# A change to a kernel

A Trainium2 kernel in raw Bass for eight cores. Each change is traced through the code before it is run; then its result is given, and at the end why.

## The inputs

From the reference program:

~~~python
kernel_name = 'mk_sandwich_d1_jaxref_1024_27425e'
def setup_inputs(seed: int = 0):
    np.random.seed(seed)
    _w = jnp.asarray
    def _L0_attn_setup():
        import jax, jax.numpy as jnp
        import numpy as np
        NUM_HEADS = 16
        WINDOW = 256
        def _sliding_window_attn(x, wq, wk, wv, wo):
            B, S, D = x.shape
            H, W = (NUM_HEADS, WINDOW)
            Dh = D // H
            nb = S // W
            def proj(w):
                y = (x @ w.T).reshape(B, nb, W, H, Dh)
                return y.transpose(0, 3, 1, 2, 4)
            q = proj(wq)
            k = proj(wk)
            v = proj(wv)
            zpad = jnp.zeros((B, H, 1, W, Dh), dtype=x.dtype)
            kpad = jnp.concatenate([zpad, k], axis=2)
            vpad = jnp.concatenate([zpad, v], axis=2)
            k2 = jnp.concatenate([kpad[:, :, :-1], kpad[:, :, 1:]], axis=3)
            v2 = jnp.concatenate([vpad[:, :, :-1], vpad[:, :, 1:]], axis=3)
            scores = jnp.einsum('bhjqd,bhjkd->bhjqk', q, k2) / jnp.sqrt(jnp.asarray(Dh, dtype=x.dtype))
            qi = jnp.arange(W)[:, None]
            ki = jnp.arange(2 * W)[None, :]
            band = (ki >= qi + 1) & (ki <= qi + W)
            kpos_ok = (jnp.arange(nb)[:, None, None] - 1) * W + ki[None] >= 0
            mask = band[None] & kpos_ok
            neg = jnp.finfo(scores.dtype).min
            scores = jnp.where(mask[None, None], scores, neg)
            attn = jax.nn.softmax(scores, axis=-1)
            out = jnp.einsum('bhjqk,bhjkd->bhjqd', attn, v2)
            out = out.transpose(0, 2, 3, 1, 4).reshape(B, S, D)
            return out @ wo.T
        key = jax.random.key(seed)
        k1, k2, k3, k4, k5 = jax.random.split(key, 5)
        B, S, D = (2, 4096, 1024)
        scale = 0.02
        return {'x': jax.random.normal(k1, (B, S, D), dtype=jnp.float32), 'wq': jax.random.normal(k2, (D, D), dtype=jnp.float32) * scale, 'wk': jax.random.normal(k3, (D, D), dtype=jnp.float32) * scale, 'wv': jax.random.normal(k4, (D, D), dtype=jnp.float32) * scale, 'wo': jax.random.normal(k5, (D, D), dtype=jnp.float32) * scale}
    _L0_attn_in = _L0_attn_setup()
    def _L0_ffn_setup():
        import jax, jax.numpy as jnp
        import numpy as np
        INPUT_SIZE = 1024
        OUTPUT_SIZE = 1024
        key = jax.random.key(seed)
        kx, kt, kp, ktn, kpn = jax.random.split(key, 5)
        x = jax.random.normal(kx, (8, 2048, INPUT_SIZE), dtype=jnp.float32)
        theta = jax.random.normal(kt, (INPUT_SIZE, OUTPUT_SIZE), dtype=jnp.float32) * 0.02
        phi = jax.random.normal(kp, (INPUT_SIZE, OUTPUT_SIZE), dtype=jnp.float32) * 0.02
        theta_noise = jax.random.normal(ktn, (INPUT_SIZE, OUTPUT_SIZE), dtype=jnp.float32) * 0.01
        phi_noise = jax.random.normal(kpn, (INPUT_SIZE, OUTPUT_SIZE), dtype=jnp.float32) * 0.01
        return {'x': x, 'theta': theta, 'phi': phi, 'theta_noise': theta_noise, 'phi_noise': phi_noise}
    _L0_ffn_in = _L0_ffn_setup()
    _d = {
        "L0_attn_x": _L0_attn_in["x"],
        "L0_attn_wq": _L0_attn_in["wq"],
        "L0_attn_wk": _L0_attn_in["wk"],
        "L0_attn_wv": _L0_attn_in["wv"],
        "L0_attn_wo": _L0_attn_in["wo"],
        "L0_ffn_theta": _L0_ffn_in["theta"],
        "L0_ffn_phi": _L0_ffn_in["phi"],
        "L0_ffn_theta_noise": _L0_ffn_in["theta_noise"],
        "L0_ffn_phi_noise": _L0_ffn_in["phi_noise"],
    }
    _x0 = _d["L0_attn_x"]
    _d["L0_attn_x"] = jax.random.normal(jax.random.fold_in(jax.random.key(seed), 1), (16, 2048, 1024), dtype=_x0.dtype)
    del _x0
    return _d
~~~

## The kernel

This version passes the check below. Parts that the changes do not touch are left out, as marked.

~~~python
import contextlib
import numpy as np
import concourse.bass as bass
import concourse.mybir as mybir
from concourse.bass_utils import run_bass_kernel_spmd
F32 = mybir.dt.float32
BF16 = mybir.dt.bfloat16
AF = mybir.ActivationFunctionType
ALU = mybir.AluOpType
AX = mybir.AxisListType
D = 1024
DH = 64
W = 256
KC = 8
HP = 8
NBLK = 8
SEQS = 2
NB = SEQS * NBLK
# ... lines 19 to 22 left out
LN_X, LN_O, LN_M = 24, 64, (104, 144)
K_, Q_, V_, O_ = range(4)
T1, T3, T2, T4 = range(4)
class Signal:
# ... lines 27 to 29 left out
    def tick(self, *key):
        self.value += 1
        self.counts[self.name, key] = self.value
        return self.sem, 1
    def land(self, *key):
        self.value += 16
        self.counts[self.name, key] = self.value
        return self.sem, 16
    def at(self, *key):
        return self, self.counts.get((self.name, key), 1) if self.draft else self.counts[self.name, key]
# ... lines 40 to 44 left out
    def wait_ge(self, *events):
        for signal, value in events:
            if value > self.past.get(signal.name, 0):
                self.past[signal.name] = value
                self.e.wait_ge(signal.sem, value)
def tiles(g, qs):
    return range(2 - qs, 3) if g % NBLK == 0 else range(3)
def work_order():
    out = []
    turn = {"d": 0, "s": 0, "banks": DB, "staged": True}
    later = []
# ... lines 56 to 60 left out
    def emit(stage, *a):
        if stage == "kq":
            g, m, which, half = a
            if half == 0:
                held["kq"] = dense_bank()
            out.append((stage, *a, held["kq"]))
        elif stage == "v":
            if a[2] == 0:
                held["v"] = (dense_bank(), dense_bank())
            out.append((stage, *a, held["v"]))
        elif stage == "o":
            g, tt, nh, third = a
            if third == 0:
# ... lines 74 to 80 stand in the diff
                held["f"] = dense_bank()
            out.append((stage, *a, held["f"]))
            if third == 2 and r == 1:
                root(b, tt, nh, nh == 1)
        elif stage == "scores":
            banks = [SB[(turn["s"] + e2) % 4] for e2 in range(2)]
            turn["s"] += 2
            out.append((stage, *a, banks))
        elif stage in ("p1", "p2", "p7"):
            out.append((stage, *a, dense_bank()))
            if stage == "p2" and a[1] == 1:
                root(a[0], 0, 0, False)
        else:
            out.append((stage, *a))
            if stage == "p5" and a[1] == 1:
                root(a[0], 1, 1, False)
            elif stage == "p4" and a[1] == 1:
                root(a[0], 1, 0, True)
            elif stage == "p3" and a[1] == 1:
                root(a[0], 0, 1, True)
# ... lines 101 to 111 left out
        for _ in range(min(n, len(steps))):
# ... lines 113 to 186 left out
    for g in range(NB):
        last = g == NB - 1
        for s in range(HP):
# ... lines 190 to 208 left out
            def nxt(stage, *a):
                if s < 7:
                    emit(stage, g, s + 1, *a)
                elif not last:
                    emit(stage, g + 1, 0, *a)
            def go(n):
                if later:
                    part(later.pop(0))
                run(dense, n)
            per = {4: [1, 1, 1, 1, 0], 5: [1, 1, 1, 1, 1], 6: [1, 1, 1, 1, 2],
                   7: [1, 2, 1, 1, 2]}.get(len(dense), [2, 2, 2, 2, 2])
            if len(dense) == 4 and s in (2, 3, 4, 5, 6):
                per = [1, 1, 1, 0, 1]
            nxt("scores", 0)
            go(per[0])
            nxt("scores", 1)
# ... lines 225 to 242 stand in the diff
                chunks = range((g - 1) * 16 // (NB - 2), min(g * 16 // (NB - 2), 16))
                for i in chunks:
                    later += trig_chunk(i)
                done = 5 if len(chunks) < 2 else 6
            if s == done:
                drain(later)
                emit("r_load", g)
            if s == (2 if last else done):
                later += x_norm(g + 2)
            if s == 7 and g == NB - 2:
# ... lines 253 to 255 left out
            if s == 6 and last:
                drain(later)
# ... lines 258 to 266 left out
    rows = rows_parts(2)
# ... lines 268 to 285 left out
    for b in range(2, NB):
        emit("res_load", b)
        rows = rows_parts(b + 1) if b + 1 < NB else []
# ... lines 289 to 294 left out
    drain(later)
    return out
def build(counts, draft):
    T = NB * W
    nc = bass.Bass("TRN2", target_bir_lowering=False, dynamic_dma_scratch_size=1024)
    x_d = nc.dram_tensor("x", [T, D], F32, kind="ExternalInput").ap()
    y_d = nc.dram_tensor("y", [T, D], F32, kind="ExternalOutput").ap()
    w_d = [nc.dram_tensor(n, [D, D], F32, kind="ExternalInput").ap() for n in ["wkT", "wqT", "wvT", "woT"]]
    tr_d = [[nc.dram_tensor(n, [D, D], F32, kind="ExternalInput").ap() for n in p]
# ... lines 304 to 307 left out
    x2_d = nc.dram_tensor("x2", [T, D], F32).ap()
    trig_d = nc.dram_tensor("trig", [2, 2, 128, KC * D], BF16).ap()
    sums_d = nc.dram_tensor("sums", [2, 2, 128, 8192], BF16).ap()
    with contextlib.ExitStack() as ctx:
        E = ctx.enter_context
        wreg = [E(nc.sbuf_tensor(f"wreg{i}", [128, 16384], BF16)) for i in range(4)]
        x_sb = E(nc.sbuf_tensor("x_sb", [128, 2048], F32))
        xth = E(nc.sbuf_tensor("xth", [128, 2048], BF16))
        xtl = E(nc.sbuf_tensor("xtl", [128, 2048], BF16))
# ... lines 317 to 327 stand in the diff
        cst = E(nc.sbuf_tensor("cst_s", [128, 8], F32))
        stats = E(nc.sbuf_tensor("stats", [128, 180], F32))
        bank = [E(nc.psum_tensor(f"pb{i}", [128, 512], F32)) for i in range(8)]
        def signal(name):
            return Signal(E(nc.semaphore(name)), name, counts, draft)
# ... lines 333 to 335 left out
        d_x, d_xt, d_trig, d_res, d_p = (signals(n, 2) for n in ["d_x", "d_xt", "d_trig", "d_res", "d_p"])
        d_y, d_sums = signals("d_y", 2), signals("d_sums", 2)
        d_wa, d_wb, d_turn = signals("d_wa", 6), signals("d_wb", 4), signals("d_turn", 4)
        pe_xt, pe_kq, pe_v, pe_o, pe_score, pe_av, pe_f, pe_prod = (
            signal(n) for n in ["pe_xt", "pe_kq", "pe_v", "pe_o", "pe_score", "pe_av", "pe_f", "pe_prod"])
        ve_own, ve_var, ve_xn, ve_xlo, ve_xtl, ve_wlo, ve_v, ve_top, ve_rec, ve_plo, ve_kq = (
            signal(n) for n in ["ve_own", "ve_var", "ve_xn", "ve_xlo", "ve_xtl", "ve_wlo", "ve_v", "ve_top", "ve_rec",
                                "ve_plo", "ve_kq"])
        ve_aolo, ve_on, ve_tsum, ve_quart, ve_tlo, ve_msum, ve_mn, ve_y, ve_sum, ve_low, ve_tot = (
            signal(n) for n in ["ve_aolo", "ve_on", "ve_tsum", "ve_quart", "ve_tlo", "ve_msum", "ve_mn", "ve_y",
                                "ve_sum", "ve_low", "ve_tot"])
        ac_xhi, ac_xth, ac_whi, ac_kq, ac_v, ac_exp, ac_mask, ac_aohi, ac_o, ac_sin, ac_thi, ac_sq, ac_root, ac_high, ac_keep = (
            signal(n) for n in ["ac_xhi", "ac_xth", "ac_whi", "ac_kq", "ac_v", "ac_exp", "ac_mask", "ac_aohi", "ac_o", "ac_sin",
                                "ac_thi", "ac_sq", "ac_root", "ac_high", "ac_keep"])
        po_rstd, po_prob, po_res, po_y, po_mn = (
            signal(n) for n in ["po_rstd", "po_prob", "po_res", "po_y", "po_mn"])
        order = work_order()
        def wh(r, kc, c0, n):
            return wreg[r][:, kc * 1024 + c0:kc * 1024 + c0 + n]
        def wl(r, kc, c0, n):
            return wreg[r][:, 8192 + kc * 1024 + c0:8192 + kc * 1024 + c0 + n]
# ... lines 357 to 371 stand in the diff
            return (kbf[:, h * 4096 + m * 512 + c0:h * 4096 + m * 512 + c0 + n] for h in range(2))
        def v_cols(g, tt, c0, n):
            return (vbf[:, (g % 2) * 4096 + h * 2048 + tt * 1024 + c0:
                        (g % 2) * 4096 + h * 2048 + tt * 1024 + c0 + n] for h in range(2))
        xts = [(xth[:], xtl[:]), (qbf[:, 0:2048], qbf[:, 2048:4096])]
# ... lines 377 to 379 left out
        def staged(which, c):
            if which == O_:
                return (r_sb[:], v_sb[:, 2048:4096])[c % 2], d_wa[4 + c % 2]
# ... lines 383 to 385 left out
            h = kc % 2
            return staged(O_, kc // 2)[0][:, h * 1024:(h + 1) * 1024]
        res = [f32w[:, 0:2048], f32w[:, 2048:4096]]
        sq, mg = f32w[:, 4096:6144], f32w[:, 6144:8192]
# ... lines 390 to 396 stand in the diff
        ta, tb = r_sb[:, 0:1024], r_sb[:, 1024:2048]
        quarter = [x_sb[:, i * 512:(i + 1) * 512] for i in range(4)]
        srow = [r_sb[:, i * 512:(i + 1) * 512] for i in range(4)]
        slo = r_sb[:].bitcast(BF16)
        def tail(b):
            return b == NB - 1
# ... lines 403 to 406 left out
        def ao_bank(s):
            return bank[AB][:] if s == 1 else bank[AB][:, (s % 2) * 256:(s % 2) * 256 + 256]
        def sync_program(e):
            sp = Issuer(e)
            def x_load(n):
                if n == 1:
                    sp.wait_ge(pe_xt.at(0))
                elif 1 < n < NB + 2:
                    sp.wait_ge(d_xt[0].now())
                elif n == NB + 2:
                    sp.wait_ge(d_xt[1].now())
                if n >= NB:
                    sp.wait_ge(d_x2.now())
                src, blk = (x_d, n) if n < NB else (x2_d, n - NB)
                for tt in range(2):
                    r0 = blk * W + tt * 128
                    e.dma_start(out=halves[tt], in_=src[r0:r0 + 128, :]).then_inc(*d_x[tt].land(n))
            def consts():
                e.dma_start(out=cst[:], in_=cst_d).then_inc(*d_const.land("cst"))
                e.dma_start(out=eye, in_=eye_d).then_inc(*d_const.land("eye"))
                e.dma_start(out=mask32, in_=mask_d).then_inc(*d_const.land("all"))
# ... lines 428 to 430 left out
            def w_load(which, c):
                stage, d_w = staged(which, c)
                if which == V_:
                    if c == 0:
                        sp.wait_ge(ac_whi.at(K_, "tile", 1), ve_wlo.at(K_, "tile", 1))
                    else:
                        sp.wait_ge(ac_whi.at(K_, c), ve_wlo.at(K_, c))
                if which == O_ and c >= 2:
                    k = 2 * (c - 2) + 1
                    sp.wait_ge(ac_whi.at(O_, "tile", k), ve_wlo.at(O_, "tile", k))
                src = w_d[which][c * 256:(c + 1) * 256, :].rearrange("(a p) d -> p a d", p=128)
                e.dma_start(out=stage.rearrange("p (a d) -> p a d", d=D), in_=src).then_inc(*d_w.land(which, c))
            def xt_rows(n):
                par = 1 if n == NB + 1 else 0
                if par:
                    sp.wait_ge(pe_score.at(NB - 1, 7, 1))
                else:
                    sp.wait_ge(ve_v.at(n - 1, 1, 1))
                sp.wait_ge(*(ac_xhi.at(n, i) for i in range(2)), *(ve_xlo.at(n, i) for i in range(2)))
                for tt in range(2):
                    for dst, src in zip(xts[par], (xnh[:, tt * 1024:(tt + 1) * 1024],
                                                   xlo[:, tt * 2048:tt * 2048 + 1024])):
                        dst = dst.rearrange("p (k t) -> p k t", t=256)[:, :, tt * 128:(tt + 1) * 128]
                        e.dma_start_transpose(out=dst, in_=src).then_inc(*d_xt[par].land(n))
            read_pt = {"by": None}
            def soft(g, hp, qs, e2):
                if e2 == 0:
                    return
                c0 = tiles(g, qs)[0] * 128
                sp.wait_ge(po_prob.at(g, hp, qs, 1))
                if read_pt["by"]:
                    sp.wait_ge(pe_av.at(*read_pt["by"]))
# ... lines 463 to 480 stand in the diff
                    *d_x2.land(g, tt))
            def r_free():
                sp.wait_ge(d_x2.now(), ve_wlo.at(O_, "tile", 7))
            chunk = {"last": None}
            def t_load(i):
                which, kc, c0 = i // 8, i % 8 // 2, i % 2 * 256
                r_free()
                if i > 0:
                    sp.wait_ge(ve_tlo.at(i - 1, 1))
                for n, dst in enumerate((ta, tb)):
                    for j in range(2):
                        r0 = (kc + 4 * j) * 128
                        src = tr_d[which][n][r0:r0 + 128, :].rearrange("p (j c) -> p j c", j=2)[:, :, c0:c0 + 256]
                        e.dma_start(out=dst[:, j * 512:(j + 1) * 512].rearrange("p (j c) -> p j c", j=2),
                                    in_=src).then_inc(*d_tin.land(i))
                chunk["last"] = i
            def t_store(i):
                which, kc, c0 = i // 8, i % 8 // 2, i % 2 * 256
                sp.wait_ge(ac_thi.at(i, 0), ve_tlo.at(i, 0))
                for n in range(2):
                    for j in range(2):
                        o = (kc + 4 * j) * D
                        dst = trig_d[which, n, :, o:o + D].rearrange("p (j c) -> p j c", j=2)[:, :, c0:c0 + 256]
                        src = obf[:, n * 1024 + j * 512:n * 1024 + (j + 1) * 512].rearrange("p (j c) -> p j c", j=2)
                        e.dma_start(out=dst, in_=src).then_inc(*d_tout.land(i, 0))
            def s_store(i):
                which, kc, c0 = i // 8, i % 8 // 2, i % 2 * 256
                sp.wait_ge(ac_thi.at(i, 1), ve_tlo.at(i, 1))
                for n in range(2):
                    dst = sums_d[which, n].rearrange("p (q k) -> p q k", q=4)[
                        :, :, kc * 512 + c0:kc * 512 + c0 + 256]
                    src = obf[:, n * 1024:(n + 1) * 1024].rearrange("p (q c) -> p q c", q=4)
                    e.dma_start(out=dst, in_=src).then_inc(*d_tout.land(i, 1))
            def r_load(g):
# ... lines 515 to 526 left out
            def sums_load(r):
                if r == 1:
                    sp.wait_ge(pe_av.at(NB - 1, 7))
                else:
                    sp.wait_ge(pe_o.at(NB - 1, 1, 1))
                for n in range(2):
                    e.dma_start(out=sums[r][n], in_=sums_d[r, n]).then_inc(*d_sums[r].land())
            def res_load(b):
                if b == 0:
                    sp.wait_ge(ve_v.at(NB - 1, 1, 1))
                if b > 1:
                    sp.wait_ge(d_y[b % 2].now())
# ... lines 539 to 542 left out
            def m_app(b, tt):
                r0 = b * W + tt * 128
                for h, done in ((0, ve_y), (1, po_y)):
                    sp.wait_ge(done.at(b, tt))
# ... lines 547 to 549 left out
            def r_turn_a(b):
                dah, dal = qrt[b % 2][0]
                if b < 4:
                    sp.wait_ge(pe_o.at(NB - 1, 1, 1))
                else:
                    sp.wait_ge(pe_prod.at(b - 2, "p3", 0), pe_prod.at(b - 2, "p3", 1))
                sp.wait_ge(ac_high.at(b, "a"), ve_low.at(b, "a"), ac_high.at(b, "a2"), ve_low.at(b, "a2"))
                for n, (c, w) in enumerate(((0, 1024), (1024, 512))):
                    for dst, src in ((dah, xnh), (dal, xlo)):
                        e.dma_start_transpose(out=dst[:, c:c + w].rearrange("p (k t) -> p k t", t=128),
                                              in_=src[:, c:c + w]).then_inc(*d_turn[n].land(b))
            def r_turn_s(b, q):
# ... lines 562 to 568 stand in the diff
                if b + 1 < NB:
                    sp.wait_ge(d_turn[0].now(), d_turn[1].now())
                    for tt in range(2):
                        r0 = (b + 1) * W + tt * 128
                        e.dma_start(out=halves[tt], in_=x2_d[r0:r0 + 128, :]).then_inc(*d_x[tt].land(NB + b + 1))
            def last_row(b):
                r0 = b * W
                for h in (1, 0):
                    sp.wait_ge(ve_y.at(b, "last", h))
                    e.dma_start(out=y_d[r0:r0 + 128, h * 512:(h + 1) * 512],
# ... lines 579 to 585 stand in the diff
                if stage in stages:
                    stages[stage](*a)
            sp.wait_ge(d_y[0].now(), d_y[1].now())
        def tensor_program(e):
            pe = Issuer(e)
# ... lines 591 to 598 left out
            def wait_xt(n, f):
                if n < 1:
                    pe.wait_ge(ac_xth.at(n, f), ve_xtl.at(n, f))
                else:
                    pe.wait_ge(d_xt[1 if n == NB + 1 else 0].at(n))
# ... lines 604 to 681 left out
            def scores(g, hp, qs, banks):
                j0 = g % NBLK == 0
                c0 = tiles(g, qs)[0] * 128
# ... lines 685 to 694 left out
                for a, z, buf, tk in pieces:
                    terms = three(*q_cols(hp, qs * 128, 128), *k_cols(hp, buf * 256 + tk, z - a))
                    for n, (q, k) in enumerate(terms):
                        for e2 in range(2):
                            rows = slice(64 * e2, 64 * e2 + 64)
# ... lines 700 to 703 left out
            def attend(g, hp):
                b, h0 = AB, (hp % 2) * 256
                pe.wait_ge(d_p[0].at(g, hp), d_p[1].at(g, hp))
                pe.wait_ge(ve_v.at(g, hp // 4, 1))
                take(b)
                plan = [(g, 0, (0, 2), (1, 1)), (g, 1, (1, 2))]
                if g % NBLK > 0:
                    plan = [(g - 1, 1, (0, 1), (1, 0)), plan[0], (g - 1, 0, (0, 0)), plan[1]]
                for n, (gv, tt, *places) in enumerate(plan):
                    for i in range(3):
                        for e2 in range(2):
                            vh, vl = v_cols(gv, tt, (2 * hp + e2) * DH, DH)
                            lv, low = ((vh, 0), (vh, 1), (vl, 0))[i]
                            (qs, p) = places[0]
                            t0 = pt_tile(low, e2, qs, p)
                            if len(places) == 2:
                                rp = pt[:, t0:t0 + 12:11, :]
                                out = bank[b][64 * e2:64 * e2 + 64, h0:h0 + 256].rearrange("p (a b) -> p a b", b=128)
                            else:
                                rp = pt[:, t0, :]
                                out = bank[b][64 * e2:64 * e2 + 64, h0 + qs * 128:h0 + qs * 128 + 128]
                            t = e.matmul(out, lv, rp, start=(n == 0 and i == 0), stop=(n == len(plan) - 1 and i == 2))
                t.then_inc(*pe_av.tick(g, hp))
                if hp > 0:
                    read_out[b] = ve_aolo.at(g, hp)
# ... lines 729 to 800 left out
        def vector_program(e):
            ve = Issuer(e)
            def own(t, *more):
                t.then_inc(*ve_own.tick())
                ve.wait_ge(ve_own.now())
            def bn(src, base, i):
                for h in range(2):
                    o = base + i * 12 + h * 6
                    t = e.bn_stats(stats[:, o:o + 6], src[:, h * 512:(h + 1) * 512])
                return t
# ... lines 811 to 818 left out
            def normed(dst, src, base, i):
                return e.tensor_scalar(dst, src, stats[:, base + 24 + 2 * i:base + 25 + 2 * i],
                                       stats[:, base + 30 + i:base + 31 + i], op0=ALU.subtract, op1=ALU.mult)
            def low(dst, src, hi):
                return e.scalar_tensor_tensor(dst, src, 1.0, hi, op0=ALU.mult, op1=ALU.subtract)
# ... lines 824 to 876 left out
            def x_app(n, i):
                ve.wait_ge(po_rstd.at("x", n))
                normed(halves[i], halves[i], LN_X, i).then_inc(*ve_xn.tick(n, i))
            def x_low(n, i):
                ve.wait_ge(ac_xhi.at(n, i))
                low(xlo[:, i * 2048:i * 2048 + 1024], halves[i], xnh[:, i * 1024:(i + 1) * 1024]).then_inc(
                    *ve_xlo.tick(n, i))
            def v(g, nh, k2, banks):
                if k2 < 3:
                    return
                for tt in range(2):
                    hi, lo = v_cols(g, tt, nh * 512, 512)
                    ve.wait_ge(ac_v.at(g, nh, tt))
                    low(lo, bank[banks[tt]][:], hi).then_inc(*ve_v.tick(g, nh, tt))
            def scores(g, hp, qs, banks):
                c0 = tiles(g, qs)[0] * 128
                col = (hp % 2) * 12 + qs * 6
                ve.wait_ge(pe_score.at(g, hp, qs))
                ve.wait_ge(ac_mask.at())
                for e2 in range(2):
                    sc = bank[banks[e2]][:, c0:384]
                    if c0 == 0:
                        edge = bank[banks[e2]][:, 0:512].rearrange("p (a b) -> p a b", b=256)[:, :, 0:128]
                        medge = mask[:].rearrange("p (a b) -> p a b", b=128)
                    else:
                        edge, medge = bank[banks[e2]][:, 256:384], mask[:, 128:256]
                    own(e.tensor_tensor(edge, edge, medge, ALU.add))
                    e.tensor_reduce(stats[:, col + e2:col + e2 + 1], sc, axis=AX.X, op=ALU.max,
                                    negate=True).then_inc(*ve_top.tick(g, hp, qs, e2))
            def recip(g, hp, qs):
                col = (hp % 2) * 12 + qs * 6
                ve.wait_ge(ac_exp.at(g, hp, qs, 1))
# ... lines 909 to 919 stand in the diff
                ve.wait_ge(ac_aohi.at(g, s))
                if g > 0:
                    ve.wait_ge(pe_o.at(g - 1, 1, 1))
# ... lines 923 to 933 stand in the diff
                    t = e.scalar_tensor_tensor(ta, ta, HALF_PI_REST, tb, op0=ALU.add, op1=ALU.add)
                else:
                    t = e.tensor_add(ta, ta, tb)
                t.then_inc(*ve_tsum.tick(i))
# ... lines 938 to 952 left out
            def t_low(i, n):
                ve.wait_ge(ac_thi.at(i, n))
                low(obf[:, 1024:2048], (tb, ta)[n], obf[:, 0:1024]).then_inc(*ve_tlo.tick(i, n))
# ... lines 956 to 968 left out
            def m_app(b, tt):
                ve.wait_ge(po_rstd.at("m", b, tt))
                row = tt * 1024
                for h in (1, 0):
# ... lines 973 to 976 left out
                    else:
# ... lines 978 to 980 left out
                        e.tensor_tensor(rh, rh, mh, ALU.add).then_inc(*ve_y.tick(b, tt))
# ... lines 982 to 987 left out
            def s_free(b):
                if b == 2:
                    ve.wait_ge(d_x2.at(NB - 1, 1))
                else:
                    ve.wait_ge(d_turn[2].at(b - 1), d_turn[3].at(b - 1))
            def r_sums(b, q):
                a11, a12, a21, a22 = quarter
                if q == 0:
                    ve.wait_ge(ve_xn.at(NB + b, 1))
# ... lines 997 to 1003 left out
            def r_low_a(b):
                ve.wait_ge(ac_high.at(b, "a"), ve_sum.at(b, 1))
                low(xlo[:, 0:1024], halves[0], xnh[:, 0:1024]).then_inc(*ve_low.tick(b, "a"))
            def r_low_a2(b):
                ve.wait_ge(ac_high.at(b, "a2"), ve_low.at(b, "a"))
                low(xlo[:, 1024:1536], quarter[3], xnh[:, 1024:1536]).then_inc(*ve_low.tick(b, "a2"))
            def r_low_s(b, q):
                c = slice(q * 1024, (q + 1) * 1024)
# ... lines 1012 to 1018 stand in the diff
                    ve.wait_ge(ve_msum.at(b - 1, tt, nh))
                elif nh == 0:
                    ve.wait_ge(ve_y.at(b - 1, tt))
                else:
                    ve.wait_ge(po_y.at(b - 1, tt))
            def total(b, r, name, held, tt, nh, prod):
# ... lines 1025 to 1027 left out
                e.tensor_tensor(part_of(r, tt, nh), bank[in_bank[r, name]][:], hold[n], ALU.add).then_inc(
# ... lines 1029 to 1075 left out
        def scalar_program(e):
            ac = Issuer(e)
            def copy(dst, src, **k):
                return e.activation(dst, src, AF.Copy, **k)
# ... lines 1080 to 1088 left out
            def wk_split(kc):
                ac.wait_ge(d_wa[(0, 5)[kc]].at("tile", kc))
                copy(wreg[K_][:, kc * 1024:(kc + 1) * 1024], f32o[:, kc * 1024:(kc + 1) * 1024]).then_inc(
                    *ac_whi.tick(K_, "tile", kc))
            def w_split(which, c):
                stage, d_w = staged(which, c)
                ac.wait_ge(d_w.at(which, c))
                if which == V_:
                    ac.wait_ge(ve_wlo.at(Q_, 3))
                copy(wreg[which][:, c * 2048:(c + 1) * 2048], stage).then_inc(*ac_whi.tick(which, c))
            def wo_hi(kc):
                ac.wait_ge(staged(O_, kc // 2)[1].at(O_, kc // 2), ve_wlo.at(V_, 3))
                copy(wreg[O_][:, kc * 1024:(kc + 1) * 1024], wo_stage(kc)).then_inc(*ac_whi.tick(O_, "tile", kc))
            def kq_out(which, g, m, b):
                ac.wait_ge(pe_kq.at(which, g, m))
                if g > 0:
                    ac.wait_ge(pe_score.at(g - 1, m, 1))
                hi, _ = k_cols(m, (g % 2) * 256, 256) if which == K_ else q_cols(m, 0, 256)
                copy(hi, bank[b][:, 0:256], scale=(1.0, 0.125)[which]).then_inc(*ac_kq.tick(which, g, m))
# ... lines 1108 to 1113 left out
            def v(g, nh, k2, banks):
                if k2 < 3:
                    return
                for tt in range(2):
                    hi, _ = v_cols(g, tt, nh * 512, 512)
                    ac.wait_ge(pe_v.at(g, nh, 3, tt))
# ... lines 1120 to 1158 stand in the diff
                ac.wait_ge(ve_tsum.at(i))
                if i < 8:
                    t = e.activation(tb, ta, AF.Sin, bias=cst[:, 0:1], scale=1.0)
                else:
                    t = e.activation(tb, ta, AF.Sin)
                t.then_inc(*ac_sin.tick(i))
            def t_high(i, n):
                if n == 0:
                    ac.wait_ge(ac_sin.at(i))
# ... lines 1168 to 1173 stand in the diff
            def s_store(i):
                o_user["at"] = d_tout.at(i, 1)
            def part_free(b, r, tt, nh):
                if b > 0:
                    ac.wait_ge((ve_y, po_y)[nh].at(b - 1, tt) if r else ve_msum.at(b - 1, tt, nh))
            def f(b, tt, nh, r, third, k):
                if third == 2:
                    ac.wait_ge(pe_f.at(b, tt, nh, r))
                    part_free(b, r, tt, nh)
                    e.activation(part_of(r, tt, nh), bank[k][:], AF.Square).then_inc(*ac_sq.tick(b, r, tt, nh))
            def m_root(b, tt, nh):
                m = part_of(1, tt, nh)
                ac.wait_ge(ve_msum.at(b, tt, nh))
                e.activation(m, m, AF.Sqrt).then_inc(*ac_root.tick(b, tt, nh))
            def high(dst, src, b, *key):
                copy(dst, src).then_inc(*ac_high.tick(b, *key))
            def r_high_a(b):
                ac.wait_ge(ve_xn.at(NB + b, 0))
                if b == 2:
                    ac.wait_ge(d_xt[1].at(NB + 1))
                else:
                    ac.wait_ge(d_turn[1].at(b - 1))
                    ac.wait_ge(d_turn[0].at(b - 1))
                high(xnh[:, 0:1024], halves[0], b, "a")
            def r_high_a2(b):
                ac.wait_ge(ve_xn.at(NB + b, 1))
                high(xnh[:, 1024:1536], quarter[3], b, "a2")
            def r_high_s(b, q):
                c = slice(q * 1024, (q + 1) * 1024)
                ac.wait_ge(ve_sum.at(b, q))
                if b == 2:
# ... lines 1205 to 1211 stand in the diff
                ac.wait_ge(pe_prod.at(b, prod, r))
                if n in hold_user:
                    ac.wait_ge(hold_user[n])
                copy(hold[n], bank[in_bank[r, bank_name]][:]).then_inc(*ac_keep.tick(b, name, r))
            def square(b, r, tt, nh):
                part = part_of(r, tt, nh)
                ac.wait_ge(ve_tot.at(b, r, tt, nh))
# ... lines 1219 to 1224 left out
            def p7(b, r, k):
                in_bank[r, "b"] = k
                if tail(b):
                    ac.wait_ge(d_turn[0].at(b), d_turn[1].at(b))
# ... lines 1229 to 1238 left out
            def p3(b, r):
                ac.wait_ge(pe_prod.at(b, "p3", r))
                part_free(b, r, 0, 1)
                e.activation(part_of(r, 0, 1), bank[in_bank[r, "a"]][:], AF.Square).then_inc(*ac_sq.tick(b, r, 0, 1))
            def p3_part(b, q):
                c = slice(q * 256, (q + 1) * 256)
                ac.wait_ge(pe_prod.at(b, "p3_part", q))
                part_free(b, 1, 0, 1)
                e.activation(part_of(1, 0, 1)[:, c], bank[in_bank[1, "a"]][:, c], AF.Square).then_inc(
                    *ac_sq.tick(b, "part", q))
            def p3_norm(b, q):
                m = part_of(1, 0, 1)[:, q * 256:(q + 1) * 256]
                ac.wait_ge(ve_msum.at(b, "part", q))
# ... lines 1252 to 1258 stand in the diff
                      "p3_norm": p3_norm}
            for stage, *a in order:
                if stage in stages:
                    stages[stage](*a)
        def gpsimd_program(e):
            po = Issuer(e)
            def rstd(base, n, *key):
                po.wait_ge(ve_var.at(*key), d_const.at("all"))
                e.tensor_tensor(stats[:, base + 30:base + 30 + n], stats[:, base + 28:base + 28 + n],
                                cst[:, 2:2 + n], ALU.pow).then_inc(*po_rstd.tick(*key))
            def norm_first():
                rstd(LN_X, 1, "x", 0, 0)
                rstd(LN_O, 1, "x", 0, 1)
            def x_rstd(n):
                rstd(LN_X, 2, "x", n)
            def r_rstd(b):
                rstd(LN_X, 2, "x", NB + b)
            def o_stat(g, tt):
                rstd(LN_O, 1, "o", g, tt)
            def m_stat(b, tt, nh, fin):
                if fin:
                    rstd(LN_M[tt], 1, "m", b, tt)
# ... lines 1281 to 1296 stand in the diff
                e.tensor_tensor(res[b % 2][:, c], res[b % 2][:, c], mg[:, c], ALU.add).then_inc(*po_y.tick(b, tt))
            def last_row(b):
                o = LN_M[0]
                rstd(o, 1, "last", b)
                mh = mg[:, 0:512]
                po.wait_ge(po_rstd.at("last", b))
                e.tensor_scalar(mh, mh, stats[:, o + 24:o + 25], stats[:, o + 30:o + 31], op0=ALU.subtract,
                                op1=ALU.mult).then_inc(*po_mn.tick(b))
            stages = {"norm_first": norm_first, "x_rstd": x_rstd, "r_rstd": r_rstd, "o_stat": o_stat,
                      "m_stat": m_stat, "soft": soft, "o_app": o_app, "m_app": m_app, "last_row": last_row}
# ... lines 1307 to 1309 left out
        block = E(nc.Block())
        @block.sync
        def _(e):
            sync_program(e)
        @block.tensor
        def _(e):
            tensor_program(e)
        @block.vector
        def _(e):
            vector_program(e)
        @block.scalar
        def _(e):
            scalar_program(e)
        @block.gpsimd
        def _(e):
# ... lines 1325 to 1375 left out
~~~

## The check

Each version is built for the chip and then run in the instruction-level simulator with its race detector on. The run must end, and the outputs must be finite and agree with the reference within bounds. A version can fail by a data race, a semaphore race, a deadlock, NaN or inf, wrong values, a read of memory that it has not written, or a refusal by the build. The simulator fills memory that was never written with NaN and refuses most reads of bytes that still belong to an earlier tile. The race detector takes semaphore waits and drains, with what follows from them, as order. Queue order serves between TensorE's matmuls and transposes, except in the row-tile case below; on another engine it does not order a compute instruction's write after an earlier compute instruction's read, whatever the distance. It also counts as data races, when nothing orders them, two engines on one PSUM bank and 32-partition quadrant, reads included; two matmuls from different row tiles of one tiling mode into one bank and quadrant; and two Pool instructions in which different Q7 cores both read or both write the same 16 partitions, the cores being counted from each operand's start partition. A wait on an engine's compute instruction covers its earlier compute instructions. Most reads of SBUF or PSUM bytes last written under another tensor's name are refused, padding included.

## Change 1, to the kernel above

~~~diff
--- before.py
+++ after.py
@@ -74,7 +74,7 @@
                 held["o"] = dense_bank()
             out.append((stage, *a, held["o"]))
             if third == 2 and nh == 1:
-                later.extend([("o_stat", g, tt), ("o_app", g, tt)])
+                later.extend([("o_stat", g, tt), ("o_app", g, tt), ("o_store", g, tt)])
         elif stage == "f":
             b, tt, nh, r, third = a
             if third == 0:
@@ -225,18 +225,20 @@
             nxt("recip", 0)
             go(per[1])
             nxt("soft", 0, 0)
+            nxt("recip", 1)
+            nxt("soft", 0, 1)
+            go(per[2])
             emit("attend", g, s)
-            nxt("recip", 1)
-            go(per[2])
-            nxt("soft", 0, 1)
             nxt("soft", 1, 0)
+            nxt("soft", 1, 1)
             if s == 0:
                 emit("xt_rows", g + 1)
-            if s > 0:
+            go(per[3])
+            if s > 1:
                 emit("attend_out", g, s)
-            go(per[3])
-            nxt("soft", 1, 1)
             go(per[4])
+            if s == 1:
+                emit("attend_out", g, s)
             if s == 0:
                 emit("x_load", g + 2)
             if s == 2 and g > 0:
@@ -317,11 +319,11 @@
         q_sb = E(nc.sbuf_tensor("q_sb", [128, 2048], F32))
         k_sb = E(nc.sbuf_tensor("k_sb", [128, 4096], F32))
         v_sb = E(nc.sbuf_tensor("v_sb", [128, 4096], F32))
-        p_sb = E(nc.sbuf_tensor("p_sb", [128, 1920], F32))
+        p_sb = E(nc.sbuf_tensor("p_sb", [128, 1152], F32))
+        phl = E(nc.sbuf_tensor("phl", [128, 3072], BF16))
         pt_sb = E(nc.sbuf_tensor("pt_sb", [128, 1536], F32))
         aoh = E(nc.sbuf_tensor("aoh", [128, 2048], BF16))
         aol = E(nc.sbuf_tensor("aol", [128, 2048], BF16))
-        o_sb = E(nc.sbuf_tensor("o_sb", [128, 1024], F32))
         r_sb = E(nc.sbuf_tensor("r_sb", [128, 2048], F32))
         xnh = E(nc.sbuf_tensor("xnh", [128, 2048], BF16))
         mask = E(nc.sbuf_tensor("mask_s", [128, 256], BF16))
@@ -357,15 +359,27 @@
         def three(hi_a, lo_a, hi_b, lo_b):
             return [(hi_a, hi_b), (hi_a, lo_b), (lo_a, hi_b)]
         eye, mask32 = pt_sb[:, 0:128], pt_sb[:, 128:384]
-        qbf, obf, kbf, vbf = (t[:].bitcast(BF16) for t in (q_sb, o_sb, k_sb, v_sb))
+        qbf, kbf, vbf = (t[:].bitcast(BF16) for t in (q_sb, k_sb, v_sb))
         pbf, ptbf, wbf = p_sb[:].bitcast(BF16), pt_sb[:].bitcast(BF16), wreg[3][:]
+        obf, xn32 = xnh[:], xnh[:].bitcast(F32)
+        shf = pbf[:, 0:2048]
         pt = ptbf.rearrange("p (t c) -> p t c", c=128)
-        def unit(e2, qs):
-            return qs * 960 + e2 * 576
+        def serial(g, hp, qs, e2):
+            return (g * HP + hp) * 4 + qs * 2 + e2
+        def unit(g, hp, qs, e2):
+            return serial(g, hp, qs, e2) % 3 * 384
+        def unit_before(g, hp, qs, e2):
+            n = serial(g, hp, qs, e2) - 3
+            return n // 32, n // 4 % 8, n // 2 % 2, n % 2
         def split(e2, qs):
-            return qs * 1920 + (768, 384)[e2], qs * 1920 + (0, 1152)[e2]
+            return qs * 1536 + e2 * 384, qs * 1536 + 768 + e2 * 384
         def pt_tile(low, e2, qs, p):
-            return qs * 12 + (6 if low == e2 else 0) + e2 * 3 + p
+            return qs * 12 + low * 6 + e2 * 3 + p
+        def before(g, hp):
+            n = g * HP + hp - 1
+            return n // HP, n % HP
+        def o_buf(g):
+            return xn32 if g < NB - 1 else p_sb[:, 0:1024]
         def q_cols(m, c0, n):
             return (qbf[:, h * 2048 + m * 256 + c0:h * 2048 + m * 256 + c0 + n] for h in range(2))
         def k_cols(m, c0, n):
@@ -390,7 +404,7 @@
         def part_of(r, tt, nh):
             o = tt * 1024 + nh * 512
             return (sq, mg)[r][:, o:o + 512]
-        qrt = [((pbf[:, 0:1536], pbf[:, 1536:3072]), (aoh[:], aol[:])),
+        qrt = [((phl[:, 0:1536], phl[:, 1536:3072]), (aoh[:], aol[:])),
                ((ptbf[:, 0:1536], ptbf[:, 1536:3072]), (xth[:], xtl[:]))]
         sums = [(wbf[:, 0:8192], wbf[:, 8192:16384]), (kbf, vbf)]
         hold = [v[:, i * 512:(i + 1) * 512] for v, n in ((q_sb, 4), (x_sb, 2)) for i in range(n)]
@@ -463,18 +477,18 @@
                 for block in range(2):
                     if block:
                         sp.wait_ge(ve_plo.at(g, hp, qs, 1))
-                    src, t0 = qs * 1920 + block * 768, qs * 12 + block * 6
+                    src, t0 = qs * 1536 + block * 768, qs * 12 + block * 6
                     if c0 == 0:
-                        e.dma_start_transpose(out=pt[:, t0:t0 + 6, :], in_=pbf[:, src:src + 768]).then_inc(
+                        e.dma_start_transpose(out=pt[:, t0:t0 + 6, :], in_=phl[:, src:src + 768]).then_inc(
                             *d_p[qs].land(g, hp))
                     else:
                         for j in range(2):
                             e.dma_start_transpose(
                                 out=pt[:, t0 + 3 * j + c0 // 128:t0 + 3 * j + 3, :],
-                                in_=pbf[:, src + j * 384 + c0:src + (j + 1) * 384]).then_inc(*d_p[qs].land(g, hp))
+                                in_=phl[:, src + j * 384 + c0:src + (j + 1) * 384]).then_inc(*d_p[qs].land(g, hp))
             def attend(g, hp):
                 read_pt["by"] = (g, hp)
-            def o_app(g, tt):
+            def o_store(g, tt):
                 r0 = g * W + tt * 128
                 sp.wait_ge(po_res.at(g, tt))
                 e.dma_start(out=x2_d[r0:r0 + 128, :], in_=r_sb[:, tt * 1024:(tt + 1) * 1024]).then_inc(
@@ -562,7 +576,7 @@
                 dsh, dsl = qrt[b % 2][1]
                 c = slice(q * 1024, (q + 1) * 1024)
                 sp.wait_ge(ac_high.at(b, "s", q), ve_low.at(b, "s", q))
-                for dst, src in ((dsh, obf), (dsl, slo)):
+                for dst, src in ((dsh, shf), (dsl, slo)):
                     e.dma_start_transpose(out=dst[:, c].rearrange("p (k t) -> p k t", t=128),
                                           in_=src[:, c]).then_inc(*d_turn[2 + q].land(b))
             def r_next(b):
@@ -579,7 +593,7 @@
                                 in_=res[b % 2][:, h * 512:(h + 1) * 512]).then_inc(*d_y[b % 2].land(b, 0, h))
             stages = {"x_load": x_load, "consts": consts, "wk_tile": wk_tile, "w_load": w_load, "xt_rows": xt_rows,
                       "soft": soft, "attend": attend,
-                      "o_app": o_app, "t_load": t_load, "t_store": t_store, "s_store": s_store, "r_load": r_load,
+                      "o_store": o_store, "t_load": t_load, "t_store": t_store, "s_store": s_store, "r_load": r_load,
                       "trig_load": trig_load, "sums_load": sums_load, "res_load": res_load, "m_app": m_app,
                       "r_turn_a": r_turn_a, "r_turn_s": r_turn_s, "r_next": r_next, "last_row": last_row}
             for stage, *a in order:
@@ -909,11 +923,13 @@
                 e.reciprocal(stats[:, col + 4:col + 6], stats[:, col + 2:col + 4]).then_inc(*ve_rec.tick(g, hp, qs))
             def soft(g, hp, qs, e2):
                 c0 = tiles(g, qs)[0] * 128
-                u, (h, l) = unit(e2, qs), split(e2, qs)
+                u, (h, l) = unit(g, hp, qs, e2), split(e2, qs)
                 col = (hp % 2) * 12 + qs * 6
                 ve.wait_ge(po_prob.at(g, hp, qs, e2))
-                e.scalar_tensor_tensor(pbf[:, l + c0:l + 384], p_sb[:, u + c0:u + 384],
-                                       stats[:, col + 4 + e2:col + 5 + e2], pbf[:, h + c0:h + 384], op0=ALU.mult,
+                if g + hp > 0:
+                    ve.wait_ge(d_p[qs].at(*before(g, hp)))
+                e.scalar_tensor_tensor(phl[:, l + c0:l + 384], p_sb[:, u + c0:u + 384],
+                                       stats[:, col + 4 + e2:col + 5 + e2], phl[:, h + c0:h + 384], op0=ALU.mult,
                                        op1=ALU.subtract).then_inc(*ve_plo.tick(g, hp, qs, e2))
             def attend_out(g, s):
                 c = ao_cols(s)
@@ -923,11 +939,11 @@
                 low(aol[:, c], ao_bank(s), aoh[:, c]).then_inc(*ve_aolo.tick(g, s))
             def o_stat(g, tt):
                 ve.wait_ge(ac_o.at(g, tt, 1))
-                own(bn(o_sb[:], LN_O, 0))
+                own(bn(o_buf(g), LN_O, 0))
                 variance(LN_O, 1, "o", g, tt)
             def o_app(g, tt):
                 ve.wait_ge(po_rstd.at("o", g, tt))
-                normed(o_sb[:], o_sb[:], LN_O, 0).then_inc(*ve_on.tick(g, tt))
+                normed(o_buf(g), o_buf(g), LN_O, 0).then_inc(*ve_on.tick(g, tt))
             def t_sum(i):
                 ve.wait_ge(d_tin.at(i))
                 if i < 8:
@@ -1012,7 +1028,7 @@
                 ve.wait_ge(ac_high.at(b, "s", q), ve_sum.at(b, 1))
                 if q == 1:
                     ve.wait_ge(ve_low.at(b, "s", 0))
-                low(slo[:, c], r_sb[:, c], obf[:, c]).then_inc(*ve_low.tick(b, "s", q))
+                low(slo[:, c], r_sb[:, c], shf[:, c]).then_inc(*ve_low.tick(b, "s", q))
             in_bank = {}
             def part_free(b, r, tt, nh):
                 if r == 0:
@@ -1120,39 +1136,41 @@
                     if g > 0:
                         ac.wait_ge(pe_av.at(g - 1, 4 * nh + 3), ve_wlo.at(O_, "tile", 7))
                     copy(hi, bank[banks[tt]][:]).then_inc(*ac_v.tick(g, nh, tt))
+            o_user = {"at": None, "rows": None}
+            def o_free():
+                if o_user["at"]:
+                    ac.wait_ge(o_user["at"])
+            def xt_rows(n):
+                o_user["rows"] = d_xt[0 if n <= NB else 1].at(n)
             def x_high(n, i):
                 ac.wait_ge(ve_xn.at(n, i))
                 if n > 1:
                     ac.wait_ge(d_xt[0].at(n - 1))
+                o_free()
                 copy(xnh[:, i * 1024:(i + 1) * 1024], halves[i]).then_inc(*ac_xhi.tick(n, i))
-            moved = {}
             def scores(g, hp, qs, banks):
                 c0 = tiles(g, qs)[0] * 128
                 col = (hp % 2) * 12 + qs * 6
                 for e2 in range(2):
-                    u = unit(e2, qs)
+                    u = unit(g, hp, qs, e2)
                     ac.wait_ge(ve_top.at(g, hp, qs, e2))
-                    if qs in moved:
-                        ac.wait_ge(moved[qs])
+                    if serial(g, hp, qs, e2) > 2:
+                        ac.wait_ge(ve_plo.at(*unit_before(g, hp, qs, e2)))
                     e.activation(p_sb[:, u + c0:u + 384], bank[banks[e2]][:, c0:384], AF.Exp,
                                  bias=stats[:, col + e2:col + e2 + 1], scale=1.0,
                                  accum_out=stats[:, col + 2 + e2:col + 3 + e2]).then_inc(*ac_exp.tick(g, hp, qs, e2))
-            def soft(g, hp, qs, e2):
-                moved[qs] = d_p[qs].at(g, hp)
             def attend_out(g, s):
                 ac.wait_ge(pe_av.at(g, s))
                 if g > 0:
                     ac.wait_ge(pe_o.at(g - 1, 1, 1))
                 copy(aoh[:, ao_cols(s)], ao_bank(s)).then_inc(*ac_aohi.tick(g, s))
-            o_user = {"at": None}
-            def o_free():
-                if o_user["at"]:
-                    ac.wait_ge(o_user["at"])
             def o(g, tt, nh, third, b):
                 if third == 2:
                     ac.wait_ge(pe_o.at(g, tt, nh))
                     o_free()
-                    copy(o_sb[:, nh * 512:(nh + 1) * 512], bank[b][:]).then_inc(*ac_o.tick(g, tt, nh))
+                    if g < NB - 1:
+                        ac.wait_ge(o_user["rows"])
+                    copy(o_buf(g)[:, nh * 512:(nh + 1) * 512], bank[b][:]).then_inc(*ac_o.tick(g, tt, nh))
             def o_app(g, tt):
                 o_user["at"] = po_res.at(g, tt)
             def t_sin(i):
@@ -1168,6 +1186,7 @@
                 else:
                     ac.wait_ge(ve_quart.at(i, 2))
                 o_free()
+                ac.wait_ge(o_user["rows"])
                 copy(obf[:, 0:1024], (tb, ta)[n]).then_inc(*ac_thi.tick(i, n))
             def t_store(i):
                 o_user["at"] = d_tout.at(i, 0)
@@ -1205,7 +1224,7 @@
                     ac.wait_ge(d_x2.at(NB - 1, 1))
                 else:
                     ac.wait_ge(d_turn[2].at(b - 1), d_turn[3].at(b - 1))
-                high(obf[:, c], r_sb[:, c], b, "s", q)
+                high(shf[:, c], r_sb[:, c], b, "s", q)
             in_bank, hold_user = {}, {}
             def keep(b, r, bank_name, name, prod):
                 n = hold_of(b, name, r)
@@ -1252,7 +1271,7 @@
                 e.activation(m, m, AF.Sqrt).then_inc(*ac_root.tick(b, "part", q))
             stages = {"consts": consts, "xt_first": xt_first, "wk_split": wk_split,
                       "w_split": w_split, "wo_hi": wo_hi, "first_kq": first_kq, "kq": kq, "v": v, "x_high": x_high,
-                      "scores": scores, "soft": soft, "attend_out": attend_out, "o": o,
+                      "scores": scores, "xt_rows": xt_rows, "attend_out": attend_out, "o": o,
                       "o_app": o_app, "t_sin": t_sin, "t_high": t_high, "t_store": t_store, "s_store": s_store,
                       "f": f, "m_root": m_root, "r_high_a": r_high_a, "r_high_a2": r_high_a2, "r_high_s": r_high_s,
                       "p1": p1, "p2": p2, "p3": p3, "p4": p4, "p5": p5, "p6": p6, "p7": p7, "p3_part": p3_part,
@@ -1281,16 +1300,16 @@
             def soft(g, hp, qs, e2):
                 c0 = tiles(g, qs)[0] * 128
                 col = (hp % 2) * 12 + qs * 6
-                u, (h, _) = unit(e2, qs), split(e2, qs)
+                u, (h, _) = unit(g, hp, qs, e2), split(e2, qs)
                 po.wait_ge(ve_rec.at(g, hp, qs))
-                if e2 == 1:
-                    po.wait_ge(ve_plo.at(g, hp, qs, 0))
-                e.tensor_scalar(pbf[:, h + c0:h + 384], p_sb[:, u + c0:u + 384], stats[:, col + 4 + e2:col + 5 + e2],
+                if g + hp > 0:
+                    po.wait_ge(d_p[qs].at(*before(g, hp)))
+                e.tensor_scalar(phl[:, h + c0:h + 384], p_sb[:, u + c0:u + 384], stats[:, col + 4 + e2:col + 5 + e2],
                                 1.0, op0=ALU.mult, op1=ALU.mult).then_inc(*po_prob.tick(g, hp, qs, e2))
             def o_app(g, tt):
                 r = r_sb[:, tt * 1024:(tt + 1) * 1024]
                 po.wait_ge(ve_on.at(g, tt), d_r.at(g))
-                e.tensor_tensor(r, r, o_sb[:], ALU.add).then_inc(*po_res.tick(g, tt))
+                e.tensor_tensor(r, r, o_buf(g), ALU.add).then_inc(*po_res.tick(g, tt))
             def m_app(b, tt):
                 c = slice(tt * 1024 + 512, tt * 1024 + 1024)
                 po.wait_ge(ve_mn.at(b, tt), d_res[b % 2].at(b))
~~~

### Trace

1. The hunks, in order.
   - `later` gains `("o_store", g, tt)`.
   - The inner loop moves `recip 1` and `soft 0 1` ahead of `attend`. It also moves `soft 1 1` earlier and shifts `attend_out`.
   - `p_sb` goes from 1920 to 1152 F32, `phl` (3072 BF16) is new and `o_sb` goes.
   - `obf` now aliases `xnh`, `xn32` is its F32 view, and `shf` is `pbf[:, 0:2048]`.
   - `unit` becomes a three-slot ring by serial number, and `split` and `pt_tile` are re-laid.
   - `o_buf` is `xn32`, or `p_sb` for the last block. `qrt[0]` uses `phl`.
   - Sync `soft` transposes from `phl`. Sync `o_app` becomes `o_store`. `r_turn_s` reads `shf`.
   - Vector `soft` waits `d_p` of the previous pair. `o_stat`, `o_app` and `r_low_s` use the new buffers.
   - Scalar drops `moved`, gains `xt_rows`, `o_free` and a `ve_plo` wait, and its `o` and `t_high` wait for the transposes of `xnh`.
   - Pool `soft` writes `phl`. Pool `o_app` reads `o_buf`.

2. Space and bounds. Per partition, `p_sb` shrinks by 3072 B, `phl` adds 6144 B and `o_sb` frees 4096 B, for a net -1024 B. The largest unit offset is 768, plus 384 gives 1152, which is the width of `p_sb`. `split(1,1)` gives 1920 and 2688, and 2688+384 = 3072, the width of `phl`. `shf` needs 2048 of 2304 BF16 columns. `o_buf` needs 1024 of 1152. All of these fit.

3. `pt` layout. The old tile index was `qs*12 + (6 if low == e2 else 0) + e2*3 + p`; the new one is `qs*12 + low*6 + e2*3 + p`. The source for block 0 is `qs*1536`, holding highs at e2*384. Block 1 at +768 holds lows. Tiles `t0 = qs*12 + block*6` receive e2=0 then e2=1. In `attend`, the stride-11 pair from (qs 0, p=1) to (qs 1, p=0) has distance 12-1 = 11, so the addressing is right. Block 0 waits `po_prob(...,1)`, and the Pool queue's e2=0 instruction lies earlier, so that wait covers both highs. Block 1 waits `ve_plo(...,1)`.

4. The p ring. Serial n writes slot n%3 after `ve_plo` of serial n-3. For hp=1 of block 0 the serials are 4 to 7, and they need 1 to 4. `ve_plo` of that serial is the vector's read of the slot, and it waits `po_prob`, which is Pool's read. Both readers are therefore done before the exp overwrites the slot.

5. Does that wait make a cycle? Serial 4k+3 (qs=1, e2=1) needs `ve_plo` of serial 4k, the same pair's (0,0). On Scalar that wait stands inside `scores 1`. On Vector, `soft 0 0` comes after `recip 0` and `go(per[1])`. Vector `recip 0` needs `ac_exp(...,0,1)`, which Scalar finished in `scores 0`, so the core chain closes. A vector step inside `go(per[1])` that waits for a Scalar step of that same `go` would block for ever. `v` with k2=3 is such a step (`ve.wait_ge(ac_v.at(g, nh, tt))`). Which steps fall there depends on `dense`, in lines 190 to 208, left out. The possibility stays open and unproved.

6. `phl` reuse. Pool and Vector write `phl[qs]` only after `d_p[qs].at(*before(g, hp))`, so the previous pair's transposes have read it and landed. A full completion count is the ordering that the Trainium skill's page on DMA names for such a dependency. For pair (0,1) `before` gives (0,0), and for (1,0) it gives (0,7). The source side is ordered.

7. The destination `pt` is the other side. Its tile index has no hp in it, so pair s+1 overwrites exactly the tiles of pair s. The only guard in sync `soft` is `if read_pt["by"]: sp.wait_ge(pe_av.at(*read_pt["by"]))`. `read_pt["by"]` is set by sync's own `attend` stage, so its value follows the order list. What does the new list put in front of `soft 0 1`?

8. Old order: `soft 0 0`, `attend(g,s)`, `recip 1`, `go`, `soft 0 1`. At `soft 0 1` of pair s+1, `read_pt["by"]` was (g,s), so the transposes waited for the matmuls that read pair s. New order: `soft 0 0`, `recip 1`, `soft 0 1`, `go(per[2])`, `attend(g,s)`.

9. First trip, g=0, s=0. No `attend` has been emitted in this loop yet, and `attend(0,0)` is still ahead. Sync reaches `soft(0,1,0,1)` with no wait on `pe_av(0,0)`. It waits `po_prob(0,1,0,1)`, then transposes `phl` into tiles from 0 to 11. `attend(0,0)` on TensorE reads `pt[:, t0:t0+12:11, :]` and tiles 0 to 11 for qs=0. Nothing else links them: the `po_prob` chain goes back to `ve_rec`, `ac_exp` and `pe_score(0,1)`, and `pe_score` for pair 1 is issued before `attend(0,0)` on TensorE.

10. Middle trip, g=3, s=4. `soft 0 1` of pair (3,5) waits `pe_av(3,3)`, since `attend(3,4)` comes after it. Tiles 0 to 11 still hold pair (3,4). The same holds at s=7 into the next block: (g+1,0) waits `pe_av(g,6)`. The last block's s=7 has no next pair and escapes.

11. Does `attend` close it from its own side? `pe.wait_ge(d_p[0].at(g, hp), d_p[1].at(g, hp))` asks only that its own pair's data landed. It cannot hold back the next pair's write. For qs=1, `soft 1 1` follows `attend`, so `pe_av(g,s)` is waited for there. Only the qs=0 half is open.

12. Remaining places. On `xnh`, `x_high` calls `o_free`, while `o` and `t_high` wait `o_user["rows"]`. That value comes from `xt_rows`, emitted at s=0, and `drain(later)` stands before `x_norm`. `attend_out` at s=1 moves after `go(per[4])`, still before `attend(g,2)`, which overwrites a half of that bank. `o_store` waits `po_res` as `o_app` did, and `r_free` uses `d_x2.now()`. No further fault follows from the printed lines.

13. Weighing. The unordered write of `pt` tiles among 0 to 11 under `attend(g,s)` is present on every trip with a next pair, from the first one, and no printed wait covers it. Wrong values could follow too, but the race detector would report the pair of accesses first. The Scalar and Vector blocking of step 5 would come earlier if `go(per[1])` holds a finishing step, but that rests on unseen lines. The forecast is a data race on `pt_sb` between the sync transposes and the attention matmuls, with deadlock as the alternative.

Verdict before the run: it fails with a data race (chance of passing: 4 in 100).

### Result

The version failed with a data race.

~~~text
RaceCondition: Single-core race (core 0)
WRITE(pt_sb) without proper synchronization with prior op READ(pt_sb) which is PE instruction #513, but this WRITE is only synchronized with PE instructions through #484. The current op is SDMA packets on HWDGE queue of SP (qSPDynamicHW) engines 0,1,2,3,4,5,6,7,8,9,10,11,12,13,14,15 (#30 on engine 0).
Prior Instruction I-2896 :  PE Matmult out=[dt.float32@pb7_set:[[512, 64], [1, 256]]] in=[dt.bfloat16@pt_sb_set+256:[[3072, 128], [1408, 2], [1, 128]], dt.bfloat16@v_sb_set+2048:[[8192, 128], [1, 64]]] start_tensor_calc=False stop_tensor_calc=False tile_size=(128, 64) tile_position=(0, 0) 
Current Instruction I-90 :  SP DmaTransposeAnt out=[dt.bfloat16@pt_sb_set+256:[[3072, 128], [128, 1], [1, 128]]] in=[dt.bfloat16@phl_set+256:[[3072, 128], [1, 128]]] tile_src_rows=16 tile_src_cols=128  update:S[d_p0]+=16
~~~

## Trying a fix

Steps 7 to 10 found this fault. The SP transpose I-90 writes `pt_sb` at offset 256, tile 2, from `phl`, while PE instruction #513, I-2896, reads that tile. The write is ordered only behind PE #484. A repair must put `attend` ahead of `soft 0 1`. Sync then waits for the reader, and every wait of that stage still points back in the list.

~~~diff
--- before.py
+++ after.py
@@ -227,7 +227,7 @@
             nxt("soft", 0, 0)
             nxt("recip", 1)
-            nxt("soft", 0, 1)
             go(per[2])
             emit("attend", g, s)
+            nxt("soft", 0, 1)
             nxt("soft", 1, 0)
             nxt("soft", 1, 1)
~~~

Sync now meets `soft 0 1` with `read_pt["by"]` equal to (g, s), so its transposes wait for the last matmul that reads pair s. The moved stage waits for nothing behind it in the list. No space total changes. The risks are faults hidden behind the first one: a finishing step in `go(per[1])` that blocks Vector against Scalar's wait on `ve_plo`, or a reuse of `xnh` placed by left-out lines. A pass is the likelier outcome. Chance of passing: 66 in 100.

The patched version deadlocked.

~~~text
DeadlockException: Deadlock detected!
simulate(): machine quiescent with 5 timeline(s) still parked — deadlock:
  Core 0: ACT waits for DVE, DVE waits for ACT.
  Core 0: ACT is stuck at I-27594 (EventSemaphore, just before kernel.py:1159): ve_plo (Sem150) is 8 and must be >= 9. DVE I-21016 (TensorScalarPtr, kernel.py:931) would add 1, but comes 4 instructions after I-21012, where DVE is stuck; 503 more instructions would add to it.
  Core 0: DVE is stuck at I-21012 (EventSemaphore, just before kernel.py:860): ac_kq (Sem166) is 16 and must be >= 17. ACT I-27599 (Activation, kernel.py:1095) would add 1, but comes 5 instructions after I-27594, where ACT is stuck; 239 more instructions would add to it.
[cut]
~~~

### A second try, on top of the first

The first fault is gone from the message, and a deadlock that it hid now shows; the rest of the message is cut. ACT at I-27594 needs `ve_plo` 9, the tick for serial 8, before the exp of serial 11 in `scores 1` of pair (0,2). DVE I-21016 would give it in `soft 0 0`, but DVE is stuck four instructions earlier at I-21012, needing `ac_kq` 17. ACT gives that at I-27599, behind its own stuck wait. That is the cycle step 5 left open, with a `kq` step likely in `go(per[1])`. The change's ring wait in Scalar `scores`, on `unit_before`, set it off. A repair must put `soft 0 0` ahead of any dense step that comes after `scores 1` and may wait for Scalar. Moving it before `go(per[1])` does so for every pair that the loop emits and keeps the ring of three.

~~~diff
--- before.py
+++ after.py
@@ -224,6 +224,6 @@
             nxt("scores", 1)
             nxt("recip", 0)
+            nxt("soft", 0, 0)
             go(per[1])
-            nxt("soft", 0, 0)
             nxt("recip", 1)
             go(per[2])
~~~

After `scores 1` Vector now meets only `recip 0` and `soft 0 0`. They need `ac_exp` of the first half, Pool's `po_prob` and the previous pair's `d_p[0]`, none of which stands behind Scalar's second exp, so the cycle opens for every trip. Nothing changes in space or slot arithmetic. The run stopped in block 0, so later uses of `xnh` by `o`, `x_high` and the trig chunks remain untested and could hide a race. A pass is more likely than not. Chance of passing: 77 in 100.

The patched version passed the check.

The run confirms both moves together, on the simulator and not on a chip. The patch cures both faults. It gives up the change's placing of `soft 0 1` ahead of `go(per[2])` and `attend`.

"A repair must" is false in both tries. A sync wait on `pe_av.at(*before(g, hp))` would also order the write, and a fourth slot of 384 would also break the cycle, though it takes 1536 B more per partition, which does not fit beside the printed tensors. "Likely in `go(per[1])`" is too weak: the wait on `ac_kq` stands before `soft` 0,0 on Vector and its tick after `scores` 1 on Scalar, and between those two stages the list held only `recip` 0 and `go(per[1])`. Which dense steps that call holds on other trips rests on left-out lines.

## Why change 1 failed

Two rules decide the case. A wait whose target another stage sets follows the emission list: `read_pt["by"]` named the right reader only while `attend` of one pair stood before `soft` 0,1 of the next. That order protected the `pt` tiles before the change. `d_p` orders the data's arrival before its own reader, never the next write after that reader.

The second rule: a wait on a stage that stands later in the list is safe only if no engine on the way to that stage waits for what the waiting engine does after it. With three slots and four units a pair, the last unit waits for its own pair's first. Before the change each `unit` had its own place, and Scalar waited through `moved` for transposes of an earlier pair, so that wait pointed back.

The Trainium skill's architecture overview says engines synchronise only through semaphores and calls unsynced access to one memory a real hazard. A chip could multiply pair 1's probabilities with pair 0's values; not run.

The trace in hindsight. The forecast was right. Steps 7 to 10 decided it.

Step 1 is false in saying that Scalar gains `o_free`: the diff only moves it up, and what is new is its call in `x_high`.

Step 9 is false in "transposes `phl` into tiles from 0 to 11" and in "tiles 0 to 11 for qs=0": in block 0, c0 = 256, so only tiles 2, 5, 8 and 11 are written, and `attend` reads the same four.

Step 12 is false in "`drain(later)` stands before `x_norm`" for the last block, where `x_norm` is queued at s == 2 and the drain printed under `done` comes at 5, its `chunks` being empty. Its "No further fault" leaves out the blocking that step 5 had kept open.

The first try's run settles step 5: the blocking was real, with a wait on `ac_kq` where the step had named `v`. Step 13 is false in placing it earlier than the race: it came at pair (0,2), and the race at pair (0,1). The patched version emits `soft` 0,0 before `go(per[1])`, so it lacks that opening.

To carry over. When a change moves a stage in an emission list, check every wait whose target is a variable set by another stage in that list. Confirm that it still names the last reader of the buffer being overwritten. When a change shrinks a ring of buffers, check too whether a wait now points at a later stage, and what each engine meets before it gets there.
